# First version of a graph-aggregation kernel with dropout, residual and layer norm: hand-synchronised streaming of adj, 32×32 block transposes, PSUM accumulation and a pipelined normalisation tail

A Trainium2 kernel in raw Bass, reviewed for correctness before it was run.

## The reference

~~~python
import numpy as np
import jax
import jax.numpy as jnp
def _softmax(x, axis=-1):
    return jax.nn.softmax(x, axis=axis)
def _gelu(x):
    return jax.nn.gelu(x, approximate=True)
def _silu(x):
    return jax.nn.silu(x)
def _sigmoid(x):
    return jax.nn.sigmoid(x)
def _layernorm(x, axis=-1, eps=1e-05):
    m = jnp.mean(x, axis=axis, keepdims=True)
    v = jnp.var(x, axis=axis, keepdims=True)
    return (x - m) / jnp.sqrt(v + eps)
def _scatter_add(tgt, idx, src, axis=0):
    return tgt.at[idx].add(src)
def _segment_sum(src, seg, n):
    return jax.ops.segment_sum(src, seg, n)
kernel_name = 'mk_adj_resnorm_d1_adj_r2_e74a3f'
def setup_inputs(seed: int=0):
    np.random.seed(seed)
    _w = jnp.asarray
    def _rec_inputs():
        import jax
        import jax.numpy as jnp
        _gk = jax.random.key(seed)
        x = -0.000929 + 1 * jax.random.normal(jax.random.fold_in(_gk, 1), (8192, 64), jnp.float32)
        _w = (1.0 + jnp.arange(8192, dtype=jnp.float32)) ** (-0.5)
        _w = _w / _w.mean()
        _pij = jnp.clip(0.000488281 * _w[:, None] * _w[None, :], 0.0, 1.0)
        _a = jax.random.uniform(jax.random.fold_in(_gk, 2), (8192, 8192)) < _pij
        _a = jnp.logical_or(_a, jnp.eye(8192, dtype=bool))
        _af = _a.astype(jnp.float32)
        _af = _af * jax.random.uniform(jax.random.fold_in(_gk, 3), (8192, 8192), jnp.float32, 0.05, 1)
        adj = _af
        return (x, adj)
    x, adj = _rec_inputs()
    def _L0_gnn_setup():
        import jax, jax.numpy as jnp
        import numpy as np
        P_DROP = 0.1
        key = jax.random.key(seed)
        k1, k2, k3 = jax.random.split(key, 3)
        N, D = (8192, 64)
        x = jax.random.normal(k1, (N, D), dtype=jnp.float32)
        adj = jax.random.uniform(k2, (N, N), dtype=jnp.float32)
        u = jax.random.uniform(k3, (N, D), dtype=jnp.float32)
        return {'x': x, 'adj': adj, 'u': u}
    _L0_gnn_all = _L0_gnn_setup()
    _L0_gnn_in = {k: v for k, v in _L0_gnn_all.items() if k in ('u',)}
    del _L0_gnn_all
    return {'x': x, 'adj': adj, 'L0_gnn_u': _L0_gnn_in['u']}
def reference(x, adj, L0_gnn_u):
    import jax
    import jax.numpy as jnp
    def _L0_gnn_ref(x, adj, u):
        import jax, jax.numpy as jnp
        import numpy as np
        P_DROP = 0.1
        keep = (u >= P_DROP).astype(x.dtype)
        x_drop = x * keep / (1.0 - P_DROP)
        return jnp.matmul(adj, x_drop)
    x = _layernorm(x + _L0_gnn_ref(x, adj, L0_gnn_u), axis=-1)
    return x
_drawn_inputs = setup_inputs
def setup_inputs(seed=0):
    import zlib
    import numpy as np
    out = dict(_drawn_inputs(seed))
    spreads = {}
    factors = {}
    for name, (base, spread) in spreads.items():
        noise = np.random.default_rng([zlib.crc32(name.encode()), seed]).standard_normal(out[name].shape)
        drawn = base * np.exp(spread * noise) if base else spread * noise
        out[name] = jnp.asarray(drawn.astype(out[name].dtype))
    for name, factor in factors.items():
        out[name] = (out[name] * factor).astype(out[name].dtype)
    return out
~~~

## The kernel

A first version; none has passed the check yet.

The kernel computes layernorm(x + adj @ dropout(x)) for an 8192×8192 adjacency matrix in 16 groups of 512 rows. Two DMA queues stream adj through a four-slot ring. VectorE transposes it in 32×32 blocks so that the contraction index lies on partitions, and TensorE accumulates into two alternating PSUM banks, with even and odd steps on separate partition halves. A small matmul against a stacked identity adds the halves and turns the result back to row-major order. VectorE then adds the residual and takes statistics while GpSimd normalises and stores, all overlapped with the next group under explicit semaphores.

~~~python
from contextlib import ExitStack
import concourse.bass as bass
from concourse import mybir
F32 = mybir.dt.float32
ALU = mybir.AluOpType
P = 128
Q = 4
B = 32
P_DROP = 0.1
EPS = 1e-5
def build(nc, x, adj, u, out):
    N, D = x.shape
    ROWS = 512
    G = N // ROWS
    KQ = N // Q
    KC = 512
    C = KQ // KC
    J = KC // B
    TH = ROWS // B // 2
    UNITS = 2 * C
    RING = 4
    W = ROWS // P
    LOADED = 16 * Q
    assert G % 2 == 0 and UNITS % RING == 0 and C % 2 == 0 and 2 * D == P
    adj_v = adj.rearrange("(g t r) (q k) -> g q r t k", g=G, r=B, q=Q)
    x_v = x.rearrange("(q k s) d -> q s k d", q=Q, s=B)
    u_v = u.rearrange("(q k s) d -> q s k d", q=Q, s=B)
    x_rows = x.rearrange("(g p w) d -> g p (w d)", g=G, w=W)
    out_rows = out.rearrange("(g p w) d -> g p (w d)", g=G, w=W)
    with ExitStack() as ctx:
        def sb(name, shape):
            return ctx.enter_context(nc.sbuf_tensor(name, shape, F32))
        def psum(name, shape):
            return ctx.enter_context(nc.psum_tensor(name, shape, F32))
        def sem(name):
            return ctx.enter_context(nc.semaphore(name))
        adj_in = sb("adj_in", [P, RING, TH * KC])
        adj_t = sb("adj_t", [P, 2, J * ROWS])
        x_drop = sb("x_drop", [P, C * J, D])
        u_sb = sb("u_sb", [P, C * J, D])
        fold = sb("fold", [P, D])
        sums = sb("sums", [P, ROWS])
        x_res = sb("x_res", [P, 2, W * D])
        h = sb("h", [P, 2, W * D])
        stats = sb("stats", [P, W, 6])
        mean_var = sb("mean_var", [P, 2, W, 2])
        var_eps = sb("var_eps", [P, W])
        neg_half = sb("neg_half", [P, W])
        rstd = sb("rstd", [P, W])
        y = sb("y", [P, 2, W * D])
        acc = [psum(f"acc{i}", [P, 512]) for i in range(2)]
        agg = psum("agg", [P, 512])
        adj_loaded = [sem(f"adj_loaded{i}") for i in range(RING)]
        x_loaded = sem("x_loaded")
        x_dropped = sem("x_dropped")
        unit_turned = sem("unit_turned")
        chunk_used = sem("chunk_used")
        group_summed = sem("group_summed")
        sums_copied = sem("sums_copied")
        agg_ready = sem("agg_ready")
        res_loaded = [sem(f"res_loaded{i}") for i in range(2)]
        h_ready = sem("h_ready")
        stats_ready = sem("stats_ready")
        stats_aggregated = sem("stats_aggregated")
        var_ready = sem("var_ready")
        rstd_ready = sem("rstd_ready")
        y_ready = sem("y_ready")
        out_stored = [sem(f"out_stored{i}") for i in range(2)]
        fold_step = sem("fold_step")
        const_ready = sem("const_ready")
        def load_units(eng, quads, g, units, first):
            for n in units:
                if not first or n >= RING:
                    eng.wait_ge(unit_turned, g * UNITS + n - RING + 1)
                c, half = n // 2, n % 2
                for q in quads:
                    dst = adj_in[q * B:(q + 1) * B, n % RING, :].rearrange("p (t k) -> p t k", t=TH)
                    src = adj_v[g, q, :, half * TH:(half + 1) * TH, c * KC:(c + 1) * KC]
                    eng.dma_start(dst, src).then_inc(adj_loaded[n % RING], 16)
        def load_stream(eng, quads):
            load_units(eng, quads, 0, range(2), True)
            for q in quads:
                eng.dma_start(x_drop[q * B:(q + 1) * B, :, :], x_v[q]).then_inc(x_loaded, 16)
                eng.dma_start(u_sb[q * B:(q + 1) * B, :, :], u_v[q]).then_inc(x_loaded, 16)
            load_units(eng, quads, 0, range(2, UNITS), True)
            with eng.Fori(1, G) as g:
                load_units(eng, quads, g, range(UNITS), False)
        block = ctx.enter_context(nc.Block())
        @block.sync
        def _(sp):
            load_stream(sp, (0, 1))
        @block.scalar
        def _(act):
            load_stream(act, (2, 3))
        @block.vector
        def _(dve):
            def turn_units(g, units, first):
                for n in units:
                    c, half = n // 2, n % 2
                    dve.wait_ge(adj_loaded[n % RING], (g * (UNITS // RING) + n // RING + 1) * LOADED)
                    if half == 0 and (not first or c >= 2):
                        dve.wait_ge(chunk_used, g * C + c - 1)
                    src = adj_in[:, n % RING, :].rearrange("p (t j r) -> p t j r", t=TH, j=J)
                    dst = adj_t[:, c % 2, :].rearrange("p (j t r) -> p t j r", j=J, r=B)
                    nc.vector.transpose(dst[:, half * TH:(half + 1) * TH], src).then_inc(unit_turned, 1)
            def copy_sums(g, b):
                dve.wait_ge(group_summed, g + 1)
                nc.vector.tensor_copy(sums[:, :], acc[b][:, :]).then_inc(sums_copied, 1)
            def residual_and_stats(g, b):
                dve.wait_ge(agg_ready, g + 1)
                dve.wait_ge(res_loaded[b], (g - b) * 8 + 16)
                if not isinstance(g, int) or g >= 2:
                    dve.wait_ge(y_ready, g - 1)
                nc.vector.scalar_tensor_tensor(out=h[:, b, :], in0=agg[:, 0:W * D], scalar=1.0 / (1.0 - P_DROP),
                                               in1=x_res[:, b, :], op0=ALU.mult, op1=ALU.add).then_inc(h_ready, 1)
                dve.wait_ge(h_ready, g + 1)
                for w in range(W):
                    nc.vector.bn_stats(out=stats[:, w, :], in_=h[:, b, w * D:(w + 1) * D]).then_inc(stats_ready, 1)
                dve.wait_ge(stats_ready, (g + 1) * W)
                for w in range(W):
                    nc.vector.bn_aggr(out=mean_var[:, b, w, :], in_=stats[:, w, :]).then_inc(stats_aggregated, 1)
                dve.wait_ge(stats_aggregated, (g + 1) * W)
            def group(g, b):
                turn_units(g, range(0, 2), False)
                copy_sums(g - 1, 1 - b)
                turn_units(g, range(2, 4), False)
                residual_and_stats(g - 1, 1 - b)
                turn_units(g, range(4, UNITS), False)
            turn_units(0, range(2), True)
            dve.wait_ge(x_loaded, 2 * Q * 16)
            for c in range(C):
                steps = slice(c * J, (c + 1) * J)
                nc.vector.scalar_tensor_tensor(out=x_drop[:, steps, :], in0=u_sb[:, steps, :], scalar=P_DROP,
                                               in1=x_drop[:, steps, :], op0=ALU.is_ge,
                                               op1=ALU.mult).then_inc(x_dropped, 1)
            turn_units(0, range(2, UNITS), True)
            group(1, 1)
            with dve.Fori(1, G // 2) as pair:
                group(2 * pair, 0)
                group(2 * pair + 1, 1)
            copy_sums(G - 1, 1)
            residual_and_stats(G - 1, 1)
        @block.tensor
        def _(pe):
            def contract(g, b, chunks, first):
                for c in chunks:
                    pe.wait_ge(unit_turned, g * UNITS + 2 * c + 2)
                    if first:
                        pe.wait_ge(x_dropped, c + 1)
                    if c == 0 and not first:
                        pe.wait_ge(sums_copied, g - 1)
                    for j in range(J):
                        half = j % 2
                        last = nc.tensor.matmul(acc[b][half * D:(half + 1) * D, :], x_drop[:, c * J + j, :],
                                                adj_t[:, c % 2, j * ROWS:(j + 1) * ROWS],
                                                start=(c == 0 and j < 2), stop=(c == C - 1 and j >= J - 2))
                    last.then_inc(chunk_used, 1)
            def fold_halves(g):
                pe.wait_ge(sums_copied, g + 1)
                for w in range(W):
                    last = nc.tensor.matmul(agg[:, w * D:(w + 1) * D],
                                            sums[:, :].rearrange("k (p w) -> k w p", w=W)[:, w, :], fold[:, :],
                                            start=True, stop=True)
                last.then_inc(agg_ready, 1)
            def group(g, b):
                contract(g, b, range(0, 1), False)
                if isinstance(g, int) and g == 1:
                    pe.wait_ge(const_ready, 1)
                fold_halves(g - 1)
                contract(g, b, range(1, C), False)
                pe.sem_inc(group_summed, 1)
            contract(0, 0, range(C), True)
            pe.sem_inc(group_summed, 1)
            group(1, 1)
            with pe.Fori(1, G // 2) as pair:
                group(2 * pair, 0)
                group(2 * pair + 1, 1)
            fold_halves(G - 1)
        @block.gpsimd
        def _(pool):
            def load_residual(g, b, first):
                if not first:
                    pool.wait_ge(h_ready, g - 1)
                pool.dma_start(x_res[:, b, :], x_rows[g]).then_inc(res_loaded[b], 16)
            def normalise(g, b, first):
                pool.wait_ge(stats_aggregated, (g + 1) * W)
                nc.gpsimd.tensor_scalar(var_eps[:, :], mean_var[:, b, :, 1], EPS, None, ALU.add).then_inc(var_ready, 1)
                pool.wait_ge(var_ready, g + 1)
                nc.gpsimd.tensor_tensor(rstd[:, :], var_eps[:, :], neg_half[:, :], ALU.pow).then_inc(rstd_ready, 1)
                pool.wait_ge(rstd_ready, g + 1)
                if not first:
                    pool.wait_ge(out_stored[b], (g - b) * 8)
                for w in range(W):
                    cols = slice(w * D, (w + 1) * D)
                    last = nc.gpsimd.tensor_scalar(y[:, b, cols], h[:, b, cols], mean_var[:, b, w, 0:1],
                                                   rstd[:, w:w + 1], ALU.subtract, ALU.mult)
                last.then_inc(y_ready, 1)
                pool.wait_ge(y_ready, g + 1)
                pool.dma_start(out_rows[g], y[:, b, :]).then_inc(out_stored[b], 16)
            load_residual(0, 0, True)
            load_residual(1, 1, True)
            nc.gpsimd.memset(fold[:, :], 0.0).then_inc(fold_step, 1)
            nc.gpsimd.memset(neg_half[:, :], -0.5).then_inc(fold_step, 1)
            pool.wait_ge(fold_step, 2)
            nc.gpsimd.affine_select(out=fold[:, :], in_=fold[:, :], compare_op=ALU.not_equal, fill=1.0, base=0,
                                    pattern=[[-1, D]], channel_multiplier=1).then_inc(fold_step, 1)
            pool.wait_ge(fold_step, 3)
            nc.gpsimd.affine_select(out=fold[:, :], in_=fold[:, :], compare_op=ALU.not_equal, fill=1.0, base=-D,
                                    pattern=[[-1, D]], channel_multiplier=1).then_inc(const_ready, 1)
            for b in range(2):
                normalise(b, b, True)
                load_residual(b + 2, b, False)
            with pool.Fori(1, G // 2 - 1) as pair:
                for b in range(2):
                    normalise(2 * pair + b, b, False)
                    load_residual(2 * pair + b + 2, b, False)
            for b in range(2):
                normalise(G - 2 + b, b, False)
            for b in range(2):
                pool.wait_ge(out_stored[b], G // 2 * 16)
def kernel(x, adj, L0_gnn_u):
    import numpy as np
    import concourse.bacc as bacc
    from concourse.bass_utils import run_bass_kernel_spmd
    nc = bacc.Bacc("TRN2", target_bir_lowering=False, num_devices=1)
    arrays, args = {}, []
    for name, a in (("x", x), ("adj", adj), ("u", L0_gnn_u)):
        a = np.ascontiguousarray(a)
        arrays[name] = a
        args.append(nc.dram_tensor(name, a.shape, mybir.dt.from_np(a.dtype), kind="ExternalInput").ap())
    out = nc.dram_tensor("out", x.shape, F32, kind="ExternalOutput").ap()
    build(nc, *args, out)
    r = run_bass_kernel_spmd(nc, [arrays], core_ids=[0])
    return r.results[0]["out"]
~~~

## The check

The check is the build for the chip, then a run in the instruction-level simulator with its race detector on. The run must end, and the outputs must be finite and agree with the reference within bounds. The ways it can end:

A. it passes
B. a data race: two accesses to the same memory (SBUF, PSUM or DRAM) that nothing orders, a PSUM bank conflict among them
C. a semaphore race: a wait that different increments can meet, or an increment or clear that is not ordered with a wait and can change what the wait sees
D. deadlock or hang: instructions wait on each other for ever, whether the build finds the cycle, the simulator stops, or the run times out
E. NaN or inf turns up in an output or on the way
F. wrong values: finite, but they differ from the reference by more than the check allows
G. a read of memory that was never written or still holds another tile's data, or an access out of bounds
H. the build refuses the kernel: no space, an operand or instruction that the hardware rules do not allow, or a check of the builder such as low-precision accumulation
I. the chip stops the program with an error

## The review, before the run

Sizes: G=16, C=4, J=16, TH=8, UNITS=8, RING=4, W=4. SBUF use is about 168 KiB per partition. PSUM use is three one-bank tensors.

**acc banks, PE to DVE (least trusted).** PE writes `acc[b]`. DVE reads it in `copy_sums` after `dve.wait_ge(group_summed, g + 1)`. That semaphore is raised only by `pe.sem_inc(group_summed, 1)`, a separate instruction after the last matmul. The last matmul's own completion update goes to another semaphore, `last.then_inc(chunk_used, 1)`.

The Trainium skill's "PSUM — Partial Sum Buffer" says a sequencer-only increment waits for earlier work to be dispatched, not completed. Its rule is to put the increment on the producing matmul or on a drain. So `group_summed` can rise while the tail matmuls of chunk 3 are still writing `acc[b]`.

Another wait could cover this. Before `copy_sums(g - 1, ...)`, DVE runs `turn_units(g, range(0, 2), False)`, which waits for `chunk_used >= g*C - 1`. For g=1 that is 3, but group 0's last chunk makes it 4. The wait for 4 comes with c=1, after the copy. The final `copy_sums(G - 1, 1)` has no later turn at all. Nothing orders the copy after the last chunk's matmuls: this is a read against a write in one bank and the same quadrants. Waiting for `chunk_used >= (g + 1) * C` would have closed it.

**acc reuse.** Group g waits `sums_copied >= g-1`, so group g-2 has been copied out. Safe.

**Accumulation flags.** `start=(c == 0 and j < 2)` opens one group on partitions 0–63 and one on 64–127. These are different quadrants, so neither clears the other's bits.

**adj_in ring.** A slot collects four DMAs × 16 = 64 per use, twice per group. The wait `(g*2 + n//4 + 1) * 64` matches. Refill waits `unit_turned >= g*8 + n - 3`, the previous occupant's completed transpose. No later DMA can fill an earlier count.

**adj_t.** Chunk index i=4g+c reuses the buffer of i-2 and waits `chunk_used >= i-1`. PE waits `g*8 + 2c + 2`. Both are exact, and both updates ride on engine instructions.

**x_drop.** Eight loads × 16 = 128, and the wait is for 128. PE waits `x_dropped >= c+1` in group 0. The in-place elementwise update is aligned.

**sums and agg.** `fold_halves(g)` waits `sums_copied >= g+1`. Before overwriting `sums`, DVE has waited for `agg_ready` in `residual_and_stats`. Before PE rewrites `agg`, DVE has passed its own `h_ready` wait and issued the next copy. Four `start=True` matmuls write disjoint columns of `agg`. Clearing bits leaves the data.

**x_res, h, mean_var, y.** Reuse is at distance two. The waits are `h_ready >= g-1`, `y_ready >= g-1` and `out_stored[b] >= (g-b)*8`. `res_loaded[b]` needs `(g-b)*8 + 16`. The `out_stored[b]` and `res_loaded[b]` waits match 16 per trip. The final wait is 128 per slot.

**Same-engine hazards.** DVE waits on `h_ready`, `stats_ready` and `stats_aggregated`. Pool waits on `var_ready`, `rstd_ready`, `y_ready` and `fold_step`. PE waits on `const_ready` before its first use of `fold`.

**Trips and deadlock.** Groups 0 and 1 are peeled and pairs 1..7 cover 2..15. Pool peels both ends. Every wait was walked for g=0, 1 and 2, and none depends on later work.

**Layout.** The transpose yields k = q·2048 + c·512 + j·32 + s, the same as `x_v`. Fold columns `(p w)` match `x_rows` and `out_rows`. `fold` has ones at p=d and p=d+64.

**Numerics.** Everything is fp32. 1/0.9 is applied in the residual, the variance is the population variance, and eps is added before the power.

**Smaller doubts.** The builder might refuse the multi-dimensional VectorE transpose or `ALU.pow` on GpSimd. Nothing shown decides either.

Chances: A 19%, B 62%, C 4%, D 2%, E 1%, F 3%, G 1%, H 7%, I 1%.

Forecast: B

## The result

The version failed with a data race.

~~~text
PsumBankConflict: PSUM bank conflict (core 0): DVE READ(acc0) and the earlier PE WRITE(acc0) both use PSUM bank 0, partitions 0-31, and nothing orders them: the earlier instruction is PE instruction #63 and engine DVE is only synchronized with PE instructions through #48. Two engines may not access one 2048-byte PSUM bank within the same 32-partition quadrant at the same time, reads included and whether or not their bytes overlap (here partitions 0-63 on PE and 0-127 on DVE): the bank is one single-ported RAM per partition and the hardware does not arbitrate. On trn2 the NEFF runs to completion and NRT reports TRAINIUM_NC_ERROR_TYPE_PSUM_COLLISION (NRT_EXEC_COMPLETED_WITH_ERR, code 1004), a colliding read can return corrupted data and a colliding Activation or DVE write is mostly dropped; measured for every pairing of a PE write, an Activation read or write and a DVE read or write in one block, clean across quadrants and across banks. Order the two with a semaphore wait, or put them on different banks. (neuron-cc's scheduler fences such pairs, in a pass concourse does not run; Tile serializes the accesses to each PSUM bank.)
Prior Instruction I-609 :  PE Matmult out=[dt.float32@acc0_set:[[512, 64], [1, 512]]] in=[dt.float32@adj_t_set+15360:[[16384, 128], [1, 512]], dt.float32@x_drop_set+3968:[[4096, 128], [1, 64]]] start_tensor_calc=False stop_tensor_calc=True tile_size=(128, 64) tile_position=(0, 0) 
Current Instruction I-357 : DVE TensorCopy wait:S[group_summed]>=1 out=[dt.float32@sums_set:[[512, 128], [1, 512]]] in=[dt.float32@acc0_set:[[512, 128], [1, 512]]]  update:S[sums_copied]++1
~~~

## The repair

A later version passed the same check. Against the failing version:

~~~diff
--- before.py
+++ after.py
@@ -44,7 +44,7 @@
         h = sb("h", [P, 2, W * D])
         stats = sb("stats", [P, W, 6])
         mean_var = sb("mean_var", [P, 2, W, 2])
-        var_eps = sb("var_eps", [P, W])
+        var_eps = sb("var_eps", [P, 2, W])
         neg_half = sb("neg_half", [P, W])
         rstd = sb("rstd", [P, W])
         y = sb("y", [P, 2, W * D])
@@ -55,7 +55,6 @@
         x_dropped = sem("x_dropped")
         unit_turned = sem("unit_turned")
         chunk_used = sem("chunk_used")
-        group_summed = sem("group_summed")
         sums_copied = sem("sums_copied")
         agg_ready = sem("agg_ready")
         res_loaded = [sem(f"res_loaded{i}") for i in range(2)]
@@ -64,6 +63,7 @@
         stats_aggregated = sem("stats_aggregated")
         var_ready = sem("var_ready")
         rstd_ready = sem("rstd_ready")
+        centred = sem("centred")
         y_ready = sem("y_ready")
         out_stored = [sem(f"out_stored{i}") for i in range(2)]
         fold_step = sem("fold_step")
@@ -104,28 +104,38 @@
                     dst = adj_t[:, c % 2, :].rearrange("p (j t r) -> p t j r", j=J, r=B)
                     nc.vector.transpose(dst[:, half * TH:(half + 1) * TH], src).then_inc(unit_turned, 1)
             def copy_sums(g, b):
-                dve.wait_ge(group_summed, g + 1)
+                dve.wait_ge(chunk_used, (g + 1) * C)
                 nc.vector.tensor_copy(sums[:, :], acc[b][:, :]).then_inc(sums_copied, 1)
-            def residual_and_stats(g, b):
+            def add_residual(g, b):
                 dve.wait_ge(agg_ready, g + 1)
                 dve.wait_ge(res_loaded[b], (g - b) * 8 + 16)
                 if not isinstance(g, int) or g >= 2:
                     dve.wait_ge(y_ready, g - 1)
                 nc.vector.scalar_tensor_tensor(out=h[:, b, :], in0=agg[:, 0:W * D], scalar=1.0 / (1.0 - P_DROP),
                                                in1=x_res[:, b, :], op0=ALU.mult, op1=ALU.add).then_inc(h_ready, 1)
-                dve.wait_ge(h_ready, g + 1)
+            def row_stats(b):
                 for w in range(W):
                     nc.vector.bn_stats(out=stats[:, w, :], in_=h[:, b, w * D:(w + 1) * D]).then_inc(stats_ready, 1)
-                dve.wait_ge(stats_ready, (g + 1) * W)
+            def aggregate_stats(b):
                 for w in range(W):
                     nc.vector.bn_aggr(out=mean_var[:, b, w, :], in_=stats[:, w, :]).then_inc(stats_aggregated, 1)
-                dve.wait_ge(stats_aggregated, (g + 1) * W)
+            def add_eps(b):
+                nc.vector.tensor_scalar(var_eps[:, b, :], mean_var[:, b, :, 1], EPS, None, ALU.add).then_inc(var_ready, 1)
             def group(g, b):
                 turn_units(g, range(0, 2), False)
                 copy_sums(g - 1, 1 - b)
                 turn_units(g, range(2, 4), False)
-                residual_and_stats(g - 1, 1 - b)
-                turn_units(g, range(4, UNITS), False)
+                add_residual(g - 1, 1 - b)
+                dve.wait_ge(h_ready, g)
+                turn_units(g, range(4, 5), False)
+                row_stats(1 - b)
+                dve.wait_ge(stats_ready, g * W)
+                turn_units(g, range(5, 6), False)
+                aggregate_stats(1 - b)
+                dve.wait_ge(stats_aggregated, g * W)
+                turn_units(g, range(6, 7), False)
+                add_eps(1 - b)
+                turn_units(g, range(7, UNITS), False)
             turn_units(0, range(2), True)
             dve.wait_ge(x_loaded, 2 * Q * 16)
             for c in range(C):
@@ -139,7 +149,13 @@
                 group(2 * pair, 0)
                 group(2 * pair + 1, 1)
             copy_sums(G - 1, 1)
-            residual_and_stats(G - 1, 1)
+            add_residual(G - 1, 1)
+            dve.wait_ge(h_ready, G)
+            row_stats(1)
+            dve.wait_ge(stats_ready, G * W)
+            aggregate_stats(1)
+            dve.wait_ge(stats_aggregated, G * W)
+            add_eps(1)
         @block.tensor
         def _(pe):
             def contract(g, b, chunks, first):
@@ -168,9 +184,7 @@
                     pe.wait_ge(const_ready, 1)
                 fold_halves(g - 1)
                 contract(g, b, range(1, C), False)
-                pe.sem_inc(group_summed, 1)
             contract(0, 0, range(C), True)
-            pe.sem_inc(group_summed, 1)
             group(1, 1)
             with pe.Fori(1, G // 2) as pair:
                 group(2 * pair, 0)
@@ -183,17 +197,18 @@
                     pool.wait_ge(h_ready, g - 1)
                 pool.dma_start(x_res[:, b, :], x_rows[g]).then_inc(res_loaded[b], 16)
             def normalise(g, b, first):
-                pool.wait_ge(stats_aggregated, (g + 1) * W)
-                nc.gpsimd.tensor_scalar(var_eps[:, :], mean_var[:, b, :, 1], EPS, None, ALU.add).then_inc(var_ready, 1)
                 pool.wait_ge(var_ready, g + 1)
-                nc.gpsimd.tensor_tensor(rstd[:, :], var_eps[:, :], neg_half[:, :], ALU.pow).then_inc(rstd_ready, 1)
-                pool.wait_ge(rstd_ready, g + 1)
+                nc.gpsimd.tensor_tensor(rstd[:, :], var_eps[:, b, :], neg_half[:, :], ALU.pow).then_inc(rstd_ready, 1)
                 if not first:
                     pool.wait_ge(out_stored[b], (g - b) * 8)
-                for w in range(W):
-                    cols = slice(w * D, (w + 1) * D)
-                    last = nc.gpsimd.tensor_scalar(y[:, b, cols], h[:, b, cols], mean_var[:, b, w, 0:1],
-                                                   rstd[:, w:w + 1], ALU.subtract, ALU.mult)
+                y_rows = y[:, b, :].rearrange("p (w d) -> p w d", w=W)
+                nc.gpsimd.tensor_tensor(y_rows, h[:, b, :].rearrange("p (w d) -> p w d", w=W),
+                                        mean_var[:, b, :, 0:1].broadcast_to([P, W, D]),
+                                        ALU.subtract).then_inc(centred, 1)
+                pool.wait_ge(rstd_ready, g + 1)
+                pool.wait_ge(centred, g + 1)
+                last = nc.gpsimd.tensor_tensor(y_rows, y_rows, rstd[:, :].rearrange("p (w d) -> p w d", d=1).broadcast_to([P, W, D]),
+                                               ALU.mult)
                 last.then_inc(y_ready, 1)
                 pool.wait_ge(y_ready, g + 1)
                 pool.dma_start(out_rows[g], y[:, b, :]).then_inc(out_stored[b], 16)
~~~

## Which parts matter

Each of these was run through the same check:

- only the part of the repair at lines 47 to 47 (from `var_eps = sb("var_eps", [P, W])`) of the failing version: was refused by the build ("AssertionError: tensor_scalar free size mismatch: AP[0] has 8 elements per partition, AP[1] has 4 elements per partition /   line 232, in kernel: build(nc, *args, out) /   line 179, in build: @block.gpsimd")
- the repair without its part at lines 47 to 47 (from `var_eps = sb("var_eps", [P, W])`) of the failing version: was refused by the build ("IndexError: too many indices for AP: access pattern is 2-dimensional, but 3 were indexed /   line 95, in build: @block.vector /   line 147, in _: group(1, 1)")

## Why

**The fault.** `contract` writes `acc[b]`, and `copy_sums` reads it on VectorE. The only wait meant to order the two is `dve.wait_ge(group_summed, g + 1)`. That semaphore is raised by `pe.sem_inc(group_summed, 1)`, a separate instruction placed after the matmuls. The matmul that ends each chunk reports its own completion elsewhere, with `last.then_inc(chunk_used, 1)`. A wait on `group_summed` therefore shows that PE reached the increment, and does not show that the matmuls in front of it finished.

**The arithmetic of the message.** The copy waits for `S[group_summed]>=1` and reads `acc0`, so it is `copy_sums(0, 0)`, called from the peeled `group(1, 1)`.

The PE write reads `x_drop_set+3968`. Since 3968 / 64 = 62 = c·J + j with J = 16, c is 3 and j is 14. The other operand agrees: `adj_t_set+15360` is 8192 + 14·512, in slot 1. With j even, the output is partitions 0–63. Counting matmuls from one, this is number 63 of group 0's 64, which fits "PE instruction #63".

"Only synchronized with PE instructions through #48" also follows. Just before the copy, `turn_units(g, range(0, 2), False)` with g = 1 and c = 0 waits for `chunk_used` ≥ 1·4 + 0 − 1 = 3. The third increment rides on the last matmul of chunk 2, which is number 3·16 = 48. All sixteen matmuls of chunk 3 are uncovered. Number 64 (j = 15) is equally unordered, but it writes partitions 64–127, and the message concerns partitions 0–31. The wait for four chunks comes only with c = 1 of group 1, after the copy.

**The cure.** One line of the repair supplies the missing order: `dve.wait_ge(chunk_used, (g + 1) * C)`. `chunk_used` rises once per chunk, C = 4 times per group, on a matmul. For g = 0 the wait is for 4, the update of matmul 64. Matmuls complete in program order, so matmul 63 is covered as well. For the final call, g = 15, it is 64, the total over the kernel. This orders the read after the writes; it does not merely quiet the checker. Deleting `group_summed` and both `pe.sem_inc` calls is clean-up, since nothing waits on them any more.

**Lines with no part in it.** The rest reworks the tail:
- the eps addition moves from GpSimd to VectorE (`add_eps`);
- the statistics are spread between `turn_units` calls;
- four per-row `tensor_scalar` calls become two broadcast `tensor_tensor` calls, ordered by `centred`.

None of these touches `acc` or the order between PE and the copy.

The part runs bear only on `var_eps`. Widening it alone is refused, because GpSimd then writes 8 elements from 4. The repair without it is refused, because `var_eps[:, b, :]` has too many indices. These show that the line and its users belong together; they say nothing about the conflict.

**What is not settled.** The new wait by itself on the failing version was not run. It is the smallest repair the evidence supports for this conflict. Since the check stopped at this conflict, whether the old tail would then have passed is not shown.

## On a chip

Harm is likely to be possible on a chip, though no chip run is shown. The Trainium skill's "PSUM — Partial Sum Buffer" says that an increment on a sequencer-only instruction can fire while the matmul is in flight, and that two engines in one bank and quadrant raise a collision (status 1004) in which the reader can get wrong data. How often the copy would really overlap the last matmuls is not shown.

## The review in hindsight

The review named the fault and its letter. The deciding step was to ask what `group_summed` proves. It saw that the increment was separate from the matmul, "a separate instruction after the last matmul", and then looked for another wait that might cover the copy.

It computed that wait as `chunk_used` 3 where 4 was needed. This is exactly the tool's "through #48". It also noted that "The wait for 4 comes with c=1, after the copy", and it proposed the wait that the repair uses.

Its two smaller doubts, the multi-dimensional VectorE transpose and `ALU.pow` on GpSimd, are answered by the later version, which keeps both and passes. They had been given little weight. No step of the review is contradicted by the runs.

## What to carry to other kernels

For each cross-engine wait, find the instruction that raises the semaphore and ask whether it is the producer itself. An increment issued as a separate `sem_inc` after matmuls does not by itself show that they have completed, so put it on the last matmul or on a drain. Then work out in numbers how far the consumer's other waits reach: here a neighbouring wait covered 48 of 64 matmuls, one chunk short. A semaphore that already rides on the producer, waited on at the right count, can replace a separate "done" signal.
